# A change to a kernel

A Trainium2 kernel in Tile for eight cores. Each change is traced through the code before it is run; then its result is given, and at the end why.

## The inputs

From the reference program:

~~~python
kernel_name = 'mk_seq_preln_d1_jaxref_r2_9c740d'
~~~

The reference program's inputs, by name, type and shape, before any split over the cores:

~~~text
L0_attn_x: bfloat16 [8, 1024, 512]
L0_attn_W_DQ: bfloat16 [512, 128]
L0_attn_W_UQ: bfloat16 [128, 512]
L0_attn_W_QR: bfloat16 [128, 256]
L0_attn_W_DKV: bfloat16 [512, 128]
L0_attn_W_UK: bfloat16 [128, 512]
L0_attn_W_UV: bfloat16 [128, 512]
L0_attn_W_KR: bfloat16 [512, 16]
L0_attn_W_O: bfloat16 [512, 512]
L0_ffn_w_gate: bfloat16 [1408, 512]
L0_ffn_w_up: bfloat16 [1408, 512]
L0_ffn_w_down: bfloat16 [512, 1408]
~~~

## The kernel

This version passes the check below.

~~~python
import ml_dtypes
import numpy as np
from concourse import mybir
BF = mybir.dt.bfloat16
F32 = mybir.dt.float32
U16 = mybir.dt.uint16
U32 = mybir.dt.uint32
ALU = mybir.AluOpType
ACTF = mybir.ActivationFunctionType
AX = mybir.AxisListType
CORES = ("core_a", "core_b", "hbm")
S, D, H, DH, DR = 1024, 512, 16, 32, 16
SCALE = 1.0 / float(np.sqrt(np.float32(48.0)))
C80 = 80.0 * SCALE
def input_shard_spec():
    return {
        "L0_attn_x": (CORES, None, None),
        "L0_ffn_w_gate": ("hbm", ("core_a", "core_b")),
        "L0_ffn_w_up": ("hbm", ("core_a", "core_b")),
        "L0_ffn_w_down": (CORES, None),
    }
def _tables():
    inv = 10000.0 ** (-np.arange(0, DR, 2, dtype=np.float32) / DR)
    ang = np.arange(S, dtype=np.float32)[None, :] * inv[:, None]
    cos = np.repeat(np.cos(ang), 2, axis=0).astype(np.float32)
    sin = np.repeat(np.sin(ang), 2, axis=0).astype(np.float32)
    cs = np.concatenate([cos, sin], 0)
    tq = np.concatenate([np.ones((32, S), np.float32), cs] * 2, 0)
    selk = np.zeros((32, 128), np.float32)
    for d in range(16):
        for o in (32, 48, 96, 112):
            selk[d, o + d] = 1.0
            selk[16 + d, o + d] = 1.0
    ident = np.eye(128, dtype=np.float32)
    onehot = np.zeros((4, 128, 32), np.float32)
    sel = np.zeros((4, 128, 128), np.float32)
    for g in range(4):
        onehot[g, :, g] = 1.0
        if g == 0:
            onehot[g, :, 4:] = 1.0
        for r in range(4):
            sel[g, 32 * r + g, 32 * r:32 * r + 32] = 1.0
    bfc = np.zeros((128, 128 + 128 + 128 + 512), np.float32)
    bfc[:, 0:128] = ident
    bfc[:, 128:256] = np.tile(selk, (4, 1))
    bfc[:, 256:384] = onehot.transpose(1, 0, 2).reshape(128, 128)
    bfc[:, 384:896] = sel.transpose(1, 0, 2).reshape(128, 512)
    return tq, np.tile(cs, (4, 1)), bfc.astype(ml_dtypes.bfloat16)
def kernel(tc, ins, outs):
    nc = tc.nc
    out = outs[0]
    V, SC, G, PE = nc.vector, nc.scalar, nc.gpsimd, nc.tensor
    tq_np, cs_np, bfc_np = _tables()
    tq_d = nc.inline_tensor(tq_np)
    cs_d = nc.inline_tensor(cs_np)
    bfc_d = nc.inline_tensor(bfc_np)
    import contextlib
    with contextlib.ExitStack() as st:
        pool = lambda name, bufs: st.enter_context(tc.sbuf_pool(name=name, bufs=bufs))
        pp = lambda name, bufs: st.enter_context(tc.psum_pool(name=name, bufs=bufs))
        cst = pool("cst", 1)
        lnp = pool("lnp", 2)
        ppool = pool("pp", 4)
        fp = pool("fp", 2)
        ob_p = pool("ob", 2)
        ps_s = pp("ps_s", 2)
        ps_o = pp("ps_o", 1)
        ps_u = pp("ps_u", 1)
        ps_a = pp("ps_a", 1)
        ps_b = pp("ps_b", 1)
        wq1_cm = tc.sbuf_pool(name="wq1", bufs=1)
        wq1 = wq1_cm.__enter__()
        xt = cst.tile([128, 8, 512], BF, name="xt")
        xv = ins["L0_attn_x"][:, :, :].rearrange("o (t p) d -> p (o t) d", p=128)
        nc.sync.dma_start(out=xt[:, 0:2, :], in_=xv[:, 0:2, :])
        wdq = cst.tile([128, 4, 128], BF, name="wdq")
        wdkv = cst.tile([128, 4, 128], BF, name="wdkv")
        wkr0 = cst.tile([128, 4, 16], BF, name="wkr0")
        wuq0 = cst.tile([128, 512], BF, name="wuq0")
        wqr0 = cst.tile([128, 256], BF, name="wqr0")
        wuk0 = cst.tile([128, 512], BF, name="wuk0")
        wuv = cst.tile([128, 512], BF, name="wuv")
        wo = cst.tile([128, 4, 512], BF, name="wo")
        tq = cst.tile([128, S], F32, name="tq")
        cst32 = cst.tile([128, S], F32, name="cst32")
        bfc = cst.tile([128, 896], BF, name="bfc")
        kview = lambda n: ins[n][:, :].rearrange("(c p) m -> p c m", p=128)
        nc.scalar.dma_start(out=bfc[:], in_=bfc_d[:, :])
        nc.scalar.dma_start(out=wdq[:], in_=kview("L0_attn_W_DQ"))
        nc.scalar.dma_start(out=wdkv[:], in_=kview("L0_attn_W_DKV"))
        nc.gpsimd.dma_start(out=wkr0[:], in_=kview("L0_attn_W_KR"))
        nc.sync.dma_start(out=wuq0[:], in_=ins["L0_attn_W_UQ"][:, :])
        nc.sync.dma_start(out=wqr0[:], in_=ins["L0_attn_W_QR"][:, :])
        nc.sync.dma_start(out=wuk0[:], in_=ins["L0_attn_W_UK"][:, :])
        nc.sync.dma_start(out=wuv[:], in_=ins["L0_attn_W_UV"][:, :])
        nc.scalar.dma_start(out=cst32[:], in_=cs_d[:, :])
        nc.sync.dma_start(out=tq[:], in_=tq_d[:, :])
        wn = wq1.tile([128, 2112], BF, name="wn")
        gv = lambda n: ins[n][:, :].rearrange("(i p) k -> p i k", p=64)
        wn_g = wn[:, 0:1408].rearrange("p (i k) -> p i k", k=128)
        nc.sync.dma_start(out=wn_g[0:64], in_=gv("L0_ffn_w_gate"))
        nc.sync.dma_start(out=wn_g[64:128], in_=gv("L0_ffn_w_up"))
        nc.sync.dma_start(out=wn[0:64, 1408:2112], in_=ins["L0_ffn_w_down"][:, 0:704])
        nc.sync.dma_start(out=wn[64:128, 1408:2112], in_=ins["L0_ffn_w_down"][:, 704:1408])
        for c in range(1, 4):
            nc.sync.dma_start(out=xt[:, 2 * c:2 * c + 2, :], in_=xv[:, 2 * c:2 * c + 2, :])
        nc.sync.dma_start(out=wo[:], in_=kview("L0_attn_W_O"))
        ident = bfc[:, 0:128]
        selk = bfc[:, 128:256]
        onehot = lambda g: bfc[:, 256 + 32 * g:288 + 32 * g]
        sel = lambda g: bfc[:, 384 + 128 * g:512 + 128 * g]
        mhalf = cst.tile([128, 2], F32, name="mhalf")
        V.memset(mhalf[:], -0.5)
        wkr = cst.tile([128, 4, 32], BF, name="wkr")
        wqp = cst.tile([128, 16, 64], BF, name="wqp")
        wkp = cst.tile([128, 16, 64], BF, name="wkp")
        def swap_pairs(dst, src):
            d = dst.rearrange("p h (i t) -> p h i t", t=2)
            s = src.rearrange("p h (i t) -> p h i t", t=2)
            G.tensor_scalar_mul(out=d[:, :, :, 0], in0=s[:, :, :, 1], scalar1=-1.0)
            G.tensor_copy(out=d[:, :, :, 1], in_=s[:, :, :, 0])
        G.tensor_copy(out=wkr[:, :, 0:16], in_=wkr0[:])
        swap_pairs(wkr[:, :, 16:32], wkr0[:])
        G.tensor_copy(out=wqp[:, :, 0:32], in_=wuq0[:].rearrange("p (h d) -> p h d", d=32))
        qr0 = wqr0[:].rearrange("p (h d) -> p h d", d=16)
        G.tensor_copy(out=wqp[:, :, 32:48], in_=qr0)
        swap_pairs(wqp[:, :, 48:64], qr0)
        G.memset(wkp[:], 0.0)
        G.tensor_copy(out=wkp[:, :, 0:32], in_=wuk0[:].rearrange("p (h d) -> p h d", d=32))
        kT = cst.tile([128, 8, S], BF, name="kT")
        vS = cst.tile([128, 8, 512], BF, name="vS")
        qTs, x2s = [], []
        mine = wq1.tile([128, 2112], BF, name="mine")
        allw = cst.tile([128, 8, 2112], BF, name="allw")
        def ln_stats(src, tag):
            mv = lnp.tile([128, 2, 2], F32, name="mv" + tag)
            for t in range(2):
                stt = lnp.tile([128, 6], F32, name="st" + tag)
                V.bn_stats(out=stt[:], in_=src(t))
                V.bn_aggr(out=mv[:, t, :], in_=stt[:])
            ve = lnp.tile([128, 2], F32, name="ve" + tag)
            V.tensor_scalar_add(out=ve[:], in0=mv[:, :, 1], scalar1=1e-5)
            rs = lnp.tile([128, 2], F32, name="rs" + tag)
            G.tensor_tensor(out=rs[:], in0=ve[:], in1=mhalf[:], op=ALU.pow)
            return mv, rs
        def project(ci):
            c0 = 256 * ci
            mv, rs = ln_stats(lambda t: xt[:, 2 * ci + t, :], "1")
            xn = lnp.tile([128, 2, 512], BF, name="xn")
            xnT = lnp.tile([128, 4, 256], BF, name="xnT")
            pt = ps_a.tile([128, 4, 256], BF, name="pt", tag="a")
            for t in range(2):
                V.tensor_scalar(out=xn[:, t, :], in0=xt[:, 2 * ci + t, :], scalar1=mv[:, t, 0:1],
                                scalar2=rs[:, t:t + 1], op0=ALU.subtract, op1=ALU.mult)
                for c in range(4):
                    PE.transpose(pt[:, c, 128 * t:128 * t + 128], xn[:, t, 128 * c:128 * c + 128], ident)
            SC.copy(out=xnT[:], in_=pt[:])
            pc = ps_b.tile([128, 512], F32, name="pc", tag="b")
            for c in range(4):
                PE.matmul(pc[:, 0:256], wdq[:, c, :], xnT[:, c, :], start=(c == 0), stop=(c == 3))
            for c in range(4):
                PE.matmul(pc[:, 256:512], wdkv[:, c, :], xnT[:, c, :], start=(c == 0), stop=(c == 3))
            cT = lnp.tile([128, 512], BF, name="cT")
            SC.copy(out=cT[:], in_=pc[:])
            pk = ps_a.tile([128, 256], F32, name="pk", tag="a")
            for c in range(4):
                PE.matmul(pk[32 * c:32 * c + 32, :], wkr[:, c, :], xnT[:, c, :], start=True, stop=True)
            krp = lnp.tile([128, 256], BF, name="krp")
            V.tensor_tensor(out=krp[:], in0=pk[:], in1=cst32[:, c0:c0 + 256], op=ALU.mult)
            qT = lnp.tile([128, 8, 256], BF, name="qT")
            for pr in range(0, 8, 2):
                pq = ps_b.tile([128, 2, 256], F32, name="pq", tag="b")
                for z in range(2):
                    PE.matmul(pq[:, z, :], wqp[:, 2 * (pr + z):2 * (pr + z) + 2, :], cT[:, 0:256], start=True, stop=True)
                V.tensor_tensor(out=qT[:, pr:pr + 2, :], in0=pq[:],
                                in1=tq[:, c0:c0 + 256].unsqueeze(1).to_broadcast([128, 2, 256]), op=ALU.mult)
                pkk = ps_a.tile([128, 2, 256], F32, name="pkk", tag="a")
                for z in range(2):
                    PE.matmul(pkk[:, z, :], wkp[:, 2 * (pr + z):2 * (pr + z) + 2, :], cT[:, 256:512], start=True, stop=False)
                    PE.matmul(pkk[:, z, :], selk, krp[:], start=False, stop=True)
                SC.copy(out=kT[:, pr:pr + 2, c0:c0 + 256], in_=pkk[:])
            for t in range(2):
                pv = ps_b.tile([128, 512], F32, name="pv", tag="b")
                PE.matmul(pv[:], cT[:, 256 + 128 * t:384 + 128 * t], wuv[:], start=True, stop=True)
                SC.copy(out=vS[:, 2 * ci + t, :], in_=pv[:])
            qTs.append(qT)
        def attention(ci):
            qT = qTs[ci]
            psum_u = ps_u.tile([128, 256], F32, name="sums")
            osb = lnp.tile([128, 4, 256], BF, name="osb")
            oT = lnp.tile([128, 4, 256], BF, name="oT")
            for g in range(4):
                po = ps_o.tile([128, 256], F32, name="po")
                for u in range(ci + 1):
                    diag = u == ci
                    w = 384 if diag else 512
                    for pr in (2 * g, 2 * g + 1):
                        sp = ps_s.tile([128, 2, 512], F32, name="sp")
                        for jj in range(2):
                            j = 2 * u + jj
                            q0 = 128 if (diag and jj == 1) else 0
                            for a in range(2):
                                PE.matmul(sp[:, a, 256 * jj:256 * jj + 256 - q0],
                                          kT[64 * a:64 * a + 64, pr, 128 * j:128 * j + 128],
                                          qT[64 * a:64 * a + 64, pr, q0:256], start=True, stop=True)
                        pb = ppool.tile([128, 2, 512], BF, name="pb")
                        SC.activation(out=pb[:, :, 0:w], in_=sp[:, :, 0:w], func=ACTF.Exp, scale=SCALE)
                        if diag:
                            blk = pb[:, :, :].rearrange("p a (b q) -> p a b q", b=2)[:, :, :, 0:128]
                            G.affine_select(out=blk, in_=blk, pattern=[[0, 2], [0, 2], [1, 128]], base=0,
                                            channel_multiplier=-1, compare_op=ALU.is_ge, fill=0.0)
                        for jj in range(2):
                            j = 2 * u + jj
                            q0 = 128 if (diag and jj == 1) else 0
                            for a in range(2):
                                h = 2 * pr + a
                                r = h % 4
                                rhs = pb[:, a, 256 * jj:256 * jj + 256 - q0]
                                PE.matmul(po[32 * r:32 * r + 32, q0:256], vS[:, j, 32 * h:32 * h + 32], rhs,
                                          start=(j == 0), stop=(j == 2 * ci + 1), skip_group_check=True)
                                PE.matmul(psum_u[32 * r:32 * r + 32, q0:256], onehot(g), rhs,
                                          start=(j == 0 and g == 0), stop=(j == 2 * ci + 1 and g == 3), skip_group_check=True)
                SC.copy(out=osb[:, g, :], in_=po[:])
            rec = lnp.tile([128, 256], BF, name="rec")
            with nc.allow_low_precision(reason="softmax normaliser in bf16"):
                V.reciprocal(out=rec[:], in_=psum_u[:])
            for g in range(4):
                pbc = ps_a.tile([128, 256], F32, name="pbc", tag="a")
                PE.matmul(pbc[:], sel(g), rec[:], start=True, stop=True)
                V.tensor_tensor(out=oT[:, g, :], in0=pbc[:], in1=osb[:, g, :], op=ALU.mult)
            x2 = lnp.tile([128, 2, 512], F32, name="x2")
            for t in range(2):
                pw = ps_b.tile([128, 512], F32, name="pw", tag="b")
                for g in range(4):
                    PE.matmul(pw[:], oT[:, g, 128 * t:128 * t + 128], wo[:, g, :], start=(g == 0), stop=(g == 3))
                V.tensor_tensor(out=x2[:, t, :], in0=pw[:], in1=xt[:, 2 * ci + t, :], op=ALU.add)
            x2s.append(x2)
        def prep_weights():
            wq = wq1.tile([128, 2112], BF, name="wq")
            wscs = []
            for (f0, f1) in ((0, 1408), (1408, 2112)):
                n = f1 - f0
                nb = n // 16
                am = wq1.tile([128, nb], F32, name=f"wam{f0}")
                V.tensor_reduce(out=am[:], in_=wn[:, f0:f1].rearrange("p (b e) -> p b e", e=16), op=ALU.max, axis=AX.X,
                                apply_absolute_value=True)
                sc = wq1.tile([128, nb], F32, name=f"wsc{f0}")
                V.tensor_scalar(out=sc[:], in0=am[:], scalar1=1.0 / 6.0, scalar2=1e-12, op0=ALU.mult, op1=ALU.max)
                ri = wq1.tile([128, nb], F32, name=f"wri{f0}")
                V.reciprocal(out=ri[:], in_=sc[:])
                V.tensor_scalar_mul(out=ri[:], in0=ri[:], scalar1=1.0 - 2.0 ** -21)
                vt = wq1.tile([128, 1408], F32, name="wv")
                mt = wq1.tile([128, 1408], F32, name="wm")
                v, m = vt[:, 0:n], mt[:, 0:n]
                e16 = lambda t: t.rearrange("p (b e) -> p b e", e=16)
                V.tensor_tensor(out=e16(v), in0=e16(wn[:, f0:f1]), in1=ri[:].unsqueeze(2).to_broadcast([128, nb, 16]), op=ALU.mult)
                V.tensor_scalar(out=m.bitcast(U32), in0=v.bitcast(U32), scalar1=0x7F800000, scalar2=0x00400000,
                                op0=ALU.bitwise_and, op1=ALU.bitwise_or)
                V.tensor_scalar(out=m, in0=m, scalar1=1.5, scalar2=float(2 ** 22), op0=ALU.max, op1=ALU.mult)
                V.tensor_tensor(out=v, in0=v, in1=m, op=ALU.add)
                V.tensor_tensor(out=v, in0=v, in1=m, op=ALU.subtract)
                if f0 == 0:
                    V.tensor_tensor(out=wq[:, 0:1408].rearrange("p (i e b) -> p i b e", e=16, b=8),
                                    in0=v.rearrange("p (i b e) -> p i b e", e=16, b=8),
                                    in1=sc[:].rearrange("p (i b) -> p i b", b=8).unsqueeze(3).to_broadcast([128, 11, 8, 16]),
                                    op=ALU.mult)
                else:
                    V.tensor_tensor(out=wq[:, 1408:2112].rearrange("p (e b) -> p b e", e=16), in0=e16(v),
                                    in1=sc[:].unsqueeze(2).to_broadcast([128, 44, 16]), op=ALU.mult)
            for (i0, i1) in ((0, 6), (6, 11)):
                n = i1 - i0
                pw = ps_a.tile([128, 6, 128], BF, name="pwt", tag="a")
                for i in range(i0, i1):
                    PE.transpose(pw[:, i - i0, :], wq[:, 128 * i:128 * i + 128], ident)
                for gu in range(2):
                    src = pw[:, 0:n, 64 * gu:64 * gu + 64].rearrange("p i (b e) -> p i b e", e=16)
                    dst = mine[:, 704 * gu:704 * gu + 704].rearrange("p (e i b) -> p i b e", e=16, b=4)[:, i0:i1]
                    V.tensor_copy(out=dst, in_=src)
            wd = wq[:, 1408:2112]
            lo, hi = ident[0:64, 0:64], ident[64:128, 64:128]
            p0 = ps_a.tile([128, 6, 64], BF, name="pd0", tag="a")
            p1 = ps_b.tile([128, 6, 64], BF, name="pd1", tag="b")
            for q in range(5):
                PE.transpose(p0[:, q, :], wd[0:64, 128 * q:128 * q + 128], lo)
            PE.transpose(p0[0:64, 5, :], wd[0:64, 640:704], lo)
            for q in range(5):
                PE.transpose(p1[:, 1 + q, :], wd[64:128, 64 + 128 * q:192 + 128 * q], hi)
            PE.transpose(p1[64:128, 0, :], wd[64:128, 0:64], hi)
            md = mine[:, 1408:2112].rearrange("p (q m) -> p q m", m=64)
            V.tensor_copy(out=md[:, 0:5, :], in_=p0[:, 0:5, :])
            V.tensor_copy(out=md[0:64, 5, :], in_=p0[0:64, 5, :])
            V.tensor_copy(out=md[:, 6:11, :], in_=p1[:, 1:6, :])
            V.tensor_copy(out=md[64:128, 5, :], in_=p1[64:128, 0, :])
            with tc.collective(replica_groups=[list(range(8))], shared_outs=[allw[:]], sems=1) as cc:
                (rv,) = cc.sems
                cc.remote_dma_broadcast_einops(allw[:], mine[:], remote_sem=rv, repeat="R p f -> S p R f")
                cc.wait_inc(rv, 16, acquire=[allw[:]])
        def quant(h, o, b, tag, dst, mul):
            n = o * 16 * b
            hv = h.rearrange("p (o e b) -> p o e b", e=16, b=b)
            am = fp.tile([128, o, b], F32, name="am" + tag)
            V.tensor_reduce(out=am[:], in_=hv.rearrange("p o e b -> p o b e"), op=ALU.max, axis=AX.X,
                            apply_absolute_value=True)
            V.tensor_scalar(out=am[:], in0=am[:], scalar1=1.0 / 6.0, scalar2=1e-12 / mul, op0=ALU.mult, op1=ALU.max)
            sc = fp.tile([128, o, b], BF, name="sc" + tag)
            ri = fp.tile([128, o, b], BF, name="ri" + tag)
            V.tensor_scalar_mul(out=sc[:], in0=am[:], scalar1=mul)
            with nc.allow_low_precision(reason="block scale in bf16"):
                V.reciprocal(out=ri[:], in_=am[:])
            bc = lambda t: t.unsqueeze(2).to_broadcast([128, o, 16, b])
            q4 = lambda t: t.rearrange("p (o e b) -> p o e b", e=16, b=b)
            v = fp.tile([128, n], BF, name="v" + tag)
            m = fp.tile([128, n], BF, name="m" + tag)
            V.tensor_tensor(out=q4(v[:]), in0=hv, in1=bc(ri[:]), op=ALU.mult)
            V.tensor_scalar(out=m[:].bitcast(U16), in0=v[:].bitcast(U16), scalar1=0x7F80, scalar2=0x0040,
                            op0=ALU.bitwise_and, op1=ALU.bitwise_or)
            V.tensor_scalar(out=m[:], in0=m[:], scalar1=1.5, scalar2=64.0, op0=ALU.max, op1=ALU.mult)
            V.tensor_tensor(out=v[:], in0=v[:], in1=m[:], op=ALU.add)
            V.tensor_tensor(out=v[:], in0=v[:], in1=m[:], op=ALU.subtract)
            G.tensor_tensor(out=q4(dst), in0=q4(v[:]), in1=bc(sc[:]), op=ALU.mult)
        def ffn(ci):
            x2 = x2s[ci]
            mv, rs = ln_stats(lambda t: x2[:, t, :], "2")
            ob = ob_p.tile([128, 2, 512], BF, name="ob")
            for t in range(2):
                xn = fp.tile([128, 512], BF, name="xn2")
                V.tensor_scalar(out=xn[:].rearrange("p (c e b) -> p c b e", e=16, b=8),
                                in0=x2[:, t, :].rearrange("p (c b e) -> p c b e", e=16, b=8),
                                scalar1=mv[:, t, 0:1], scalar2=rs[:, t:t + 1], op0=ALU.subtract, op1=ALU.mult)
                xq = fp.tile([128, 512], BF, name="xq")
                quant(xn[:], 4, 8, "x", xq[:], 1.0)
                pt = ps_a.tile([128, 4, 128], BF, name="ptx", tag="a")
                for c in range(4):
                    PE.transpose(pt[:, c, :], xq[:, 128 * c:128 * c + 128], ident)
                xqT = fp.tile([128, 4, 128], BF, name="xqT")
                SC.copy(out=xqT[:], in_=pt[:])
                h = fp.tile([128, 1408], BF, name="h")
                for cc in range(4):
                    hf, o = cc // 2, 352 * (cc % 2)
                    pg = ps_a.tile([128, 352], F32, name="pg", tag="a")
                    pu = ps_b.tile([128, 352], F32, name="pu", tag="b")
                    for c in range(4):
                        PE.matmul(pg[:], xqT[:, c, :], allw[:, 2 * c + hf, o:o + 352], start=(c == 0), stop=(c == 3))
                    for c in range(4):
                        PE.matmul(pu[:], xqT[:, c, :], allw[:, 2 * c + hf, 704 + o:704 + o + 352], start=(c == 0), stop=(c == 3))
                    th = fp.tile([128, 352], BF, name="th")
                    SC.activation(out=th[:], in_=pg[:], func=ACTF.Tanh, scale=0.5)
                    us = fp.tile([128, 352], BF, name="us")
                    SC.copy(out=us[:], in_=pu[:])
                    V.scalar_tensor_tensor(out=th[:], in0=th[:], scalar=1.0, in1=pg[:], op0=ALU.add, op1=ALU.mult)
                    G.tensor_tensor(out=h[:, 352 * cc:352 * cc + 352], in0=th[:], in1=us[:], op=ALU.mult)
                hq = fp.tile([128, 1408], BF, name="hq")
                quant(h[:], 2, 44, "h", hq[:], 0.5)
                hT = fp.tile([128, 11, 128], BF, name="hT")
                for (q0, q1, ps, tg) in ((0, 6, ps_a, "a"), (6, 11, ps_b, "b")):
                    ph = ps.tile([128, 6, 128], BF, name="ph" + tg, tag=tg)
                    for q in range(q0, q1):
                        PE.transpose(ph[:, q - q0, :], hq[:, 128 * q:128 * q + 128], ident)
                    SC.copy(out=hT[:, q0:q1, :], in_=ph[:, 0:q1 - q0, :])
                pdn = ps_b.tile([128, 8, 64], F32, name="pdn", tag="b")
                for q in range(11):
                    PE.matmul(pdn[:], hT[:, q, :], allw[:, :, 1408 + 64 * q:1472 + 64 * q], start=(q == 0), stop=(q == 10))
                V.tensor_tensor(out=ob[:, t, :], in0=pdn[:].rearrange("p r m -> p (r m)"), in1=x2[:, t, :], op=ALU.add)
            ev = ev_p.tile([128, 8, 1024], BF, name="ev")
            with tc.collective(replica_groups=[list(range(8))], shared_outs=[ev[:]], sems=1) as cc:
                (rv,) = cc.sems
                cc.remote_dma_broadcast_einops(ev[:], ob[:].rearrange("p t d -> p (t d)"), remote_sem=rv, repeat="R p f -> S p R f")
                cc.wait_inc(rv, 16, acquire=[ev[:]])
            for t in range(2):
                r0 = 256 * ci + 128 * t
                nc.sync.dma_start(out=out[:, r0:r0 + 128, :].rearrange("r p d -> p r d"), in_=ev[:, :, 512 * t:512 * t + 512])
        project(0)
        prep_weights()
        wq1_cm.__exit__(None, None, None)
        ev_p = st.enter_context(tc.sbuf_pool(name="evp", bufs=1, reuse_waits="tile"))
        project(1)
        attention(0)
        project(2)
        attention(1)
        ffn(0)
        project(3)
        attention(2)
        ffn(1)
        attention(3)
        ffn(2)
        ffn(3)
~~~

## The check

Each version is built for the chip and then run in the instruction-level simulator with its race detector on. The run must end, and the outputs must be finite and agree with the reference within bounds. A version can fail by a data race, a semaphore race, a deadlock, NaN or inf, wrong values, a read of memory that it has not written, or a refusal by the build. The simulator fills memory that was never written with NaN and refuses most reads of bytes that still belong to an earlier tile. Tile gives a tile its slot at its first write; tiles of one tag take their slots in the order in which the code first writes them, while other ready work may be reordered; a deadlock over slots is found when the kernel is built.

## Change 1, to the kernel above

~~~diff
--- before.py
+++ after.py
@@ -145,96 +145,128 @@
             return mv, rs
         def project(ci):
             c0 = 256 * ci
-            mv, rs = ln_stats(lambda t: xt[:, 2 * ci + t, :], "1")
-            xn = lnp.tile([128, 2, 512], BF, name="xn")
-            xnT = lnp.tile([128, 4, 256], BF, name="xnT")
-            pt = ps_a.tile([128, 4, 256], BF, name="pt", tag="a")
-            for t in range(2):
-                V.tensor_scalar(out=xn[:, t, :], in0=xt[:, 2 * ci + t, :], scalar1=mv[:, t, 0:1],
-                                scalar2=rs[:, t:t + 1], op0=ALU.subtract, op1=ALU.mult)
+            L = {}
+            def p_ln():
+                mv, rs = ln_stats(lambda t: xt[:, 2 * ci + t, :], "1")
+                xn = lnp.tile([128, 2, 512], BF, name="xn")
+                for t in range(2):
+                    V.tensor_scalar(out=xn[:, t, :], in0=xt[:, 2 * ci + t, :], scalar1=mv[:, t, 0:1],
+                                    scalar2=rs[:, t:t + 1], op0=ALU.subtract, op1=ALU.mult)
+                L["xn"] = xn
+            def p_tr():
+                xnT = lnp.tile([128, 4, 256], BF, name="xnT")
+                pt = ps_a.tile([128, 4, 256], BF, name="pt", tag="a")
+                for t in range(2):
+                    for c in range(4):
+                        PE.transpose(pt[:, c, 128 * t:128 * t + 128], L["xn"][:, t, 128 * c:128 * c + 128], ident)
+                SC.copy(out=xnT[:], in_=pt[:])
+                L["xnT"] = xnT
+            def p_c():
+                xnT = L["xnT"]
+                pc = ps_b.tile([128, 512], F32, name="pc", tag="b")
                 for c in range(4):
-                    PE.transpose(pt[:, c, 128 * t:128 * t + 128], xn[:, t, 128 * c:128 * c + 128], ident)
-            SC.copy(out=xnT[:], in_=pt[:])
-            pc = ps_b.tile([128, 512], F32, name="pc", tag="b")
-            for c in range(4):
-                PE.matmul(pc[:, 0:256], wdq[:, c, :], xnT[:, c, :], start=(c == 0), stop=(c == 3))
-            for c in range(4):
-                PE.matmul(pc[:, 256:512], wdkv[:, c, :], xnT[:, c, :], start=(c == 0), stop=(c == 3))
-            cT = lnp.tile([128, 512], BF, name="cT")
-            SC.copy(out=cT[:], in_=pc[:])
-            pk = ps_a.tile([128, 256], F32, name="pk", tag="a")
-            for c in range(4):
-                PE.matmul(pk[32 * c:32 * c + 32, :], wkr[:, c, :], xnT[:, c, :], start=True, stop=True)
-            krp = lnp.tile([128, 256], BF, name="krp")
-            V.tensor_tensor(out=krp[:], in0=pk[:], in1=cst32[:, c0:c0 + 256], op=ALU.mult)
-            qT = lnp.tile([128, 8, 256], BF, name="qT")
-            for pr in range(0, 8, 2):
-                pq = ps_b.tile([128, 2, 256], F32, name="pq", tag="b")
-                for z in range(2):
-                    PE.matmul(pq[:, z, :], wqp[:, 2 * (pr + z):2 * (pr + z) + 2, :], cT[:, 0:256], start=True, stop=True)
-                V.tensor_tensor(out=qT[:, pr:pr + 2, :], in0=pq[:],
-                                in1=tq[:, c0:c0 + 256].unsqueeze(1).to_broadcast([128, 2, 256]), op=ALU.mult)
-                pkk = ps_a.tile([128, 2, 256], F32, name="pkk", tag="a")
-                for z in range(2):
-                    PE.matmul(pkk[:, z, :], wkp[:, 2 * (pr + z):2 * (pr + z) + 2, :], cT[:, 256:512], start=True, stop=False)
-                    PE.matmul(pkk[:, z, :], selk, krp[:], start=False, stop=True)
-                SC.copy(out=kT[:, pr:pr + 2, c0:c0 + 256], in_=pkk[:])
-            for t in range(2):
-                pv = ps_b.tile([128, 512], F32, name="pv", tag="b")
-                PE.matmul(pv[:], cT[:, 256 + 128 * t:384 + 128 * t], wuv[:], start=True, stop=True)
-                SC.copy(out=vS[:, 2 * ci + t, :], in_=pv[:])
-            qTs.append(qT)
+                    PE.matmul(pc[:, 0:256], wdq[:, c, :], xnT[:, c, :], start=(c == 0), stop=(c == 3))
+                for c in range(4):
+                    PE.matmul(pc[:, 256:512], wdkv[:, c, :], xnT[:, c, :], start=(c == 0), stop=(c == 3))
+                cT = lnp.tile([128, 512], BF, name="cT")
+                SC.copy(out=cT[:], in_=pc[:])
+                pk = ps_a.tile([128, 256], F32, name="pk", tag="a")
+                for c in range(4):
+                    PE.matmul(pk[32 * c:32 * c + 32, :], wkr[:, c, :], xnT[:, c, :], start=True, stop=True)
+                krp = lnp.tile([128, 256], BF, name="krp")
+                V.tensor_tensor(out=krp[:], in0=pk[:], in1=cst32[:, c0:c0 + 256], op=ALU.mult)
+                qT = lnp.tile([128, 8, 256], BF, name="qT")
+                qTs.append(qT)
+                L.update(cT=cT, krp=krp, qT=qT)
+            def p_q(pr):
+                def f():
+                    pq = ps_b.tile([128, 2, 256], F32, name="pq", tag="b")
+                    for z in range(2):
+                        PE.matmul(pq[:, z, :], wqp[:, 2 * (pr + z):2 * (pr + z) + 2, :], L["cT"][:, 0:256], start=True, stop=True)
+                    V.tensor_tensor(out=L["qT"][:, pr:pr + 2, :], in0=pq[:],
+                                    in1=tq[:, c0:c0 + 256].unsqueeze(1).to_broadcast([128, 2, 256]), op=ALU.mult)
+                return f
+            def p_k(pr):
+                def f():
+                    pkk = ps_a.tile([128, 2, 256], F32, name="pkk", tag="a")
+                    for z in range(2):
+                        PE.matmul(pkk[:, z, :], wkp[:, 2 * (pr + z):2 * (pr + z) + 2, :], L["cT"][:, 256:512], start=True, stop=False)
+                        PE.matmul(pkk[:, z, :], selk, L["krp"][:], start=False, stop=True)
+                    SC.copy(out=kT[:, pr:pr + 2, c0:c0 + 256], in_=pkk[:])
+                return f
+            def p_v(t):
+                def f():
+                    pv = (ps_b if t else ps_a).tile([128, 512], F32, name=f"pv{t}", tag="b" if t else "a")
+                    PE.matmul(pv[:], L["cT"][:, 256 + 128 * t:384 + 128 * t], wuv[:], start=True, stop=True)
+                    SC.copy(out=vS[:, 2 * ci + t, :], in_=pv[:])
+                return f
+            steps = [(p_ln, 0.0, 0.0, 0.0), (p_tr, 0.55, 1.0, 4.0), (p_c, 1.2, 0.5, 1.2)]
+            for i, pr in enumerate((0, 2, 4, 6)):
+                steps.append((p_q(pr), 0.3, 0.0, 0.9 if i == 0 else 0.2))
+                steps.append((p_k(pr), 0.55, 0.5, 0.2))
+                if i == 0:
+                    steps.append((p_v(0), 0.3, 0.5, 0.3))
+                    steps.append((p_v(1), 0.3, 0.5, 0.3))
+            return steps
         def attention(ci):
-            qT = qTs[ci]
-            psum_u = ps_u.tile([128, 256], F32, name="sums")
-            osb = lnp.tile([128, 4, 256], BF, name="osb")
-            oT = lnp.tile([128, 4, 256], BF, name="oT")
-            for g in range(4):
-                po = ps_o.tile([128, 256], F32, name="po")
-                for u in range(ci + 1):
-                    diag = u == ci
-                    w = 384 if diag else 512
-                    for pr in (2 * g, 2 * g + 1):
-                        sp = ps_s.tile([128, 2, 512], F32, name="sp")
-                        for jj in range(2):
-                            j = 2 * u + jj
-                            q0 = 128 if (diag and jj == 1) else 0
-                            for a in range(2):
-                                PE.matmul(sp[:, a, 256 * jj:256 * jj + 256 - q0],
-                                          kT[64 * a:64 * a + 64, pr, 128 * j:128 * j + 128],
-                                          qT[64 * a:64 * a + 64, pr, q0:256], start=True, stop=True)
-                        pb = ppool.tile([128, 2, 512], BF, name="pb")
-                        SC.activation(out=pb[:, :, 0:w], in_=sp[:, :, 0:w], func=ACTF.Exp, scale=SCALE)
-                        if diag:
-                            blk = pb[:, :, :].rearrange("p a (b q) -> p a b q", b=2)[:, :, :, 0:128]
-                            G.affine_select(out=blk, in_=blk, pattern=[[0, 2], [0, 2], [1, 128]], base=0,
-                                            channel_multiplier=-1, compare_op=ALU.is_ge, fill=0.0)
-                        for jj in range(2):
-                            j = 2 * u + jj
-                            q0 = 128 if (diag and jj == 1) else 0
-                            for a in range(2):
-                                h = 2 * pr + a
-                                r = h % 4
-                                rhs = pb[:, a, 256 * jj:256 * jj + 256 - q0]
+            units = [(g, u, pr) for g in range(4) for u in range(ci + 1) for pr in (2 * g, 2 * g + 1)]
+            A = {}
+            last = 2 * ci + 1
+            def qk(n):
+                g, u, pr = units[n]
+                qT = qTs[ci]
+                diag = u == ci
+                w = 384 if diag else 512
+                sp = ps_s.tile([128, 2, 512], F32, name="sp")
+                for jj in range(2):
+                    j = 2 * u + jj
+                    q0 = 128 if (diag and jj == 1) else 0
+                    for a in range(2):
+                        PE.matmul(sp[:, a, 256 * jj:256 * jj + 256 - q0],
+                                  kT[64 * a:64 * a + 64, pr, 128 * j:128 * j + 128],
+                                  qT[64 * a:64 * a + 64, pr, q0:256], start=True, stop=True)
+                pb = ppool.tile([128, 2, 512], BF, name="pb")
+                SC.activation(out=pb[:, :, 0:w], in_=sp[:, :, 0:w], func=ACTF.Exp, scale=SCALE)
+                if diag:
+                    blk = pb[:, :, :].rearrange("p a (b q) -> p a b q", b=2)[:, :, :, 0:128]
+                    G.affine_select(out=blk, in_=blk, pattern=[[0, 2], [0, 2], [1, 128]], base=0,
+                                    channel_multiplier=-1, compare_op=ALU.is_ge, fill=0.0)
+                A[n] = pb
+            def av(n):
+                g, u, pr = units[n]
+                diag = u == ci
+                pb = A.pop(n)
+                if n == 0:
+                    A["u"] = ps_u.tile([128, 256], F32, name="sums")
+                    A["osb"] = lnp.tile([128, 4, 256], BF, name="osb")
+                if u == 0 and pr == 2 * g:
+                    A["po"] = ps_o.tile([128, 256], F32, name="po")
+                po, pu = A["po"], A["u"]
+                for jj in range(2):
+                    j = 2 * u + jj
+                    q0 = 128 if (diag and jj == 1) else 0
+                    for what in range(2):
+                        for a in range(2):
+                            h = 2 * pr + a
+                            r = h % 4
+                            rhs = pb[:, a, 256 * jj:256 * jj + 256 - q0]
+                            if what == 0:
                                 PE.matmul(po[32 * r:32 * r + 32, q0:256], vS[:, j, 32 * h:32 * h + 32], rhs,
-                                          start=(j == 0), stop=(j == 2 * ci + 1), skip_group_check=True)
-                                PE.matmul(psum_u[32 * r:32 * r + 32, q0:256], onehot(g), rhs,
-                                          start=(j == 0 and g == 0), stop=(j == 2 * ci + 1 and g == 3), skip_group_check=True)
-                SC.copy(out=osb[:, g, :], in_=po[:])
-            rec = lnp.tile([128, 256], BF, name="rec")
-            with nc.allow_low_precision(reason="softmax normaliser in bf16"):
-                V.reciprocal(out=rec[:], in_=psum_u[:])
-            for g in range(4):
-                pbc = ps_a.tile([128, 256], F32, name="pbc", tag="a")
-                PE.matmul(pbc[:], sel(g), rec[:], start=True, stop=True)
-                V.tensor_tensor(out=oT[:, g, :], in0=pbc[:], in1=osb[:, g, :], op=ALU.mult)
-            x2 = lnp.tile([128, 2, 512], F32, name="x2")
-            for t in range(2):
-                pw = ps_b.tile([128, 512], F32, name="pw", tag="b")
-                for g in range(4):
-                    PE.matmul(pw[:], oT[:, g, 128 * t:128 * t + 128], wo[:, g, :], start=(g == 0), stop=(g == 3))
-                V.tensor_tensor(out=x2[:, t, :], in0=pw[:], in1=xt[:, 2 * ci + t, :], op=ALU.add)
-            x2s.append(x2)
+                                          start=(j == 0), stop=(j == last), skip_group_check=True)
+                            else:
+                                PE.matmul(pu[32 * r:32 * r + 32, q0:256], onehot(g), rhs,
+                                          start=(j == 0 and g == 0), stop=(j == last and g == 3), skip_group_check=True)
+                if u == ci and pr == 2 * g + 1:
+                    SC.copy(out=A["osb"][:, g, :], in_=po[:])
+                if n == len(units) - 1:
+                    usb = lnp.tile([128, 256], F32, name="usb")
+                    SC.copy(out=usb[:], in_=pu[:])
+                    rec = lnp.tile([128, 256], BF, name="rec")
+                    with nc.allow_low_precision(reason="softmax normaliser in bf16"):
+                        V.reciprocal(out=rec[:], in_=usb[:])
+                    recs[ci] = (rec, A["osb"])
+            return units, qk, av
+        recs = {}
         def prep_weights():
             wq = wq1.tile([128, 2112], BF, name="wq")
             wscs = []
@@ -319,68 +351,197 @@
             V.tensor_tensor(out=v[:], in0=v[:], in1=m[:], op=ALU.subtract)
             G.tensor_tensor(out=q4(dst), in0=q4(v[:]), in1=bc(sc[:]), op=ALU.mult)
         def ffn(ci):
-            x2 = x2s[ci]
-            mv, rs = ln_stats(lambda t: x2[:, t, :], "2")
-            ob = ob_p.tile([128, 2, 512], BF, name="ob")
-            for t in range(2):
-                xn = fp.tile([128, 512], BF, name="xn2")
-                V.tensor_scalar(out=xn[:].rearrange("p (c e b) -> p c b e", e=16, b=8),
-                                in0=x2[:, t, :].rearrange("p (c b e) -> p c b e", e=16, b=8),
-                                scalar1=mv[:, t, 0:1], scalar2=rs[:, t:t + 1], op0=ALU.subtract, op1=ALU.mult)
-                xq = fp.tile([128, 512], BF, name="xq")
-                quant(xn[:], 4, 8, "x", xq[:], 1.0)
-                pt = ps_a.tile([128, 4, 128], BF, name="ptx", tag="a")
-                for c in range(4):
-                    PE.transpose(pt[:, c, :], xq[:, 128 * c:128 * c + 128], ident)
-                xqT = fp.tile([128, 4, 128], BF, name="xqT")
-                SC.copy(out=xqT[:], in_=pt[:])
-                h = fp.tile([128, 1408], BF, name="h")
-                for cc in range(4):
+            F = {}
+            base = 256 * ci
+            def bcast(g):
+                def f():
+                    rec, osb = recs[ci]
+                    if g == 0:
+                        F["oT"] = lnp.tile([128, 4, 256], BF, name="oT")
+                        F["x2"] = lnp.tile([128, 2, 512], F32, name="x2")
+                        F["ob"] = ob_p.tile([128, 2, 512], BF, name="ob")
+                    ps, tg = ((ps_a, "a"), (ps_b, "b"))[g % 2]
+                    pbc = ps.tile([128, 256], F32, name="pbc" + tg, tag=tg)
+                    PE.matmul(pbc[:], sel(g), rec[:], start=True, stop=True)
+                    V.tensor_tensor(out=F["oT"][:, g, :], in0=pbc[:], in1=osb[:, g, :], op=ALU.mult)
+                return f
+            def wout(t):
+                def f():
+                    ps, tg = ((ps_a, "a"), (ps_b, "b"))[t]
+                    pw = ps.tile([128, 512], F32, name="pw" + tg, tag=tg)
+                    for g in range(4):
+                        PE.matmul(pw[:], F["oT"][:, g, 128 * t:128 * t + 128], wo[:, g, :], start=(g == 0), stop=(g == 3))
+                    V.tensor_tensor(out=F["x2"][:, t, :], in0=pw[:], in1=xt[:, 2 * ci + t, :], op=ALU.add)
+                    if t == 1:
+                        x2 = F["x2"]
+                        mv, rs = ln_stats(lambda t: x2[:, t, :], "2")
+                        for t2 in range(2):
+                            xn = fp.tile([128, 512], BF, name="xn2")
+                            V.tensor_scalar(out=xn[:].rearrange("p (c e b) -> p c b e", e=16, b=8),
+                                            in0=x2[:, t2, :].rearrange("p (c b e) -> p c b e", e=16, b=8),
+                                            scalar1=mv[:, t2, 0:1], scalar2=rs[:, t2:t2 + 1], op0=ALU.subtract, op1=ALU.mult)
+                            xq = fp.tile([128, 512], BF, name="xq")
+                            quant(xn[:], 4, 8, "x", xq[:], 1.0)
+                            F["xq", t2] = xq
+                return f
+            def xtr(t):
+                def f():
+                    pt = ps_a.tile([128, 4, 128], BF, name="ptx", tag="a")
+                    for c in range(4):
+                        PE.transpose(pt[:, c, :], F["xq", t][:, 128 * c:128 * c + 128], ident)
+                    xqT = fp.tile([128, 4, 128], BF, name="xqT")
+                    SC.copy(out=xqT[:], in_=pt[:])
+                    F["xqT", t] = xqT
+                    F["h", t] = fp.tile([128, 1408], BF, name="h")
+                    F["hq", t] = fp.tile([128, 1408], BF, name="hq")
+                return f
+            def gate(t, cc):
+                def f():
                     hf, o = cc // 2, 352 * (cc % 2)
                     pg = ps_a.tile([128, 352], F32, name="pg", tag="a")
+                    for c in range(4):
+                        PE.matmul(pg[:], F["xqT", t][:, c, :], allw[:, 2 * c + hf, o:o + 352], start=(c == 0), stop=(c == 3))
+                    th = fp.tile([128, 352], BF, name="th")
+                    SC.activation(out=th[:], in_=pg[:], func=ACTF.Tanh, scale=0.5)
+                    V.scalar_tensor_tensor(out=th[:], in0=th[:], scalar=1.0, in1=pg[:], op0=ALU.add, op1=ALU.mult)
+                    F["th"] = th
+                return f
+            def up(t, cc):
+                def f():
+                    hf, o = cc // 2, 352 * (cc % 2)
                     pu = ps_b.tile([128, 352], F32, name="pu", tag="b")
                     for c in range(4):
-                        PE.matmul(pg[:], xqT[:, c, :], allw[:, 2 * c + hf, o:o + 352], start=(c == 0), stop=(c == 3))
-                    for c in range(4):
-                        PE.matmul(pu[:], xqT[:, c, :], allw[:, 2 * c + hf, 704 + o:704 + o + 352], start=(c == 0), stop=(c == 3))
-                    th = fp.tile([128, 352], BF, name="th")
-                    SC.activation(out=th[:], in_=pg[:], func=ACTF.Tanh, scale=0.5)
+                        PE.matmul(pu[:], F["xqT", t][:, c, :], allw[:, 2 * c + hf, 704 + o:704 + o + 352], start=(c == 0), stop=(c == 3))
                     us = fp.tile([128, 352], BF, name="us")
                     SC.copy(out=us[:], in_=pu[:])
-                    V.scalar_tensor_tensor(out=th[:], in0=th[:], scalar=1.0, in1=pg[:], op0=ALU.add, op1=ALU.mult)
-                    G.tensor_tensor(out=h[:, 352 * cc:352 * cc + 352], in0=th[:], in1=us[:], op=ALU.mult)
-                hq = fp.tile([128, 1408], BF, name="hq")
-                quant(h[:], 2, 44, "h", hq[:], 0.5)
-                hT = fp.tile([128, 11, 128], BF, name="hT")
-                for (q0, q1, ps, tg) in ((0, 6, ps_a, "a"), (6, 11, ps_b, "b")):
-                    ph = ps.tile([128, 6, 128], BF, name="ph" + tg, tag=tg)
-                    for q in range(q0, q1):
-                        PE.transpose(ph[:, q - q0, :], hq[:, 128 * q:128 * q + 128], ident)
-                    SC.copy(out=hT[:, q0:q1, :], in_=ph[:, 0:q1 - q0, :])
-                pdn = ps_b.tile([128, 8, 64], F32, name="pdn", tag="b")
-                for q in range(11):
-                    PE.matmul(pdn[:], hT[:, q, :], allw[:, :, 1408 + 64 * q:1472 + 64 * q], start=(q == 0), stop=(q == 10))
-                V.tensor_tensor(out=ob[:, t, :], in0=pdn[:].rearrange("p r m -> p (r m)"), in1=x2[:, t, :], op=ALU.add)
-            ev = ev_p.tile([128, 8, 1024], BF, name="ev")
-            with tc.collective(replica_groups=[list(range(8))], shared_outs=[ev[:]], sems=1) as cc:
-                (rv,) = cc.sems
-                cc.remote_dma_broadcast_einops(ev[:], ob[:].rearrange("p t d -> p (t d)"), remote_sem=rv, repeat="R p f -> S p R f")
-                cc.wait_inc(rv, 16, acquire=[ev[:]])
+                    G.tensor_tensor(out=F["h", t][:, 352 * cc:352 * cc + 352], in0=F["th"][:], in1=us[:], op=ALU.mult)
+                    if cc % 2 == 1:
+                        sl = slice(704 * hf, 704 * hf + 704)
+                        quant(F["h", t][:, sl], 1, 44, "h", F["hq", t][:, sl], 0.5)
+                return f
+            def htr(t):
+                def f():
+                    hq = F["hq", t]
+                    hT = fp.tile([128, 11, 128], BF, name="hT")
+                    for (q0, q1, ps, tg) in ((0, 5, ps_a, "a"), (5, 11, ps_b, "b")):
+                        ph = ps.tile([128, 6, 128], BF, name="ph" + tg, tag=tg)
+                        for q in range(q0, q1):
+                            PE.transpose(ph[:, q - q0, :], hq[:, 128 * q:128 * q + 128], ident)
+                        SC.copy(out=hT[:, q0:q1, :], in_=ph[:, 0:q1 - q0, :])
+                    F["hT", t] = hT
+                return f
+            def down(t):
+                def f():
+                    ps, tg = ((ps_a, "a"), (ps_b, "b"))[t]
+                    pdn = ps.tile([128, 8, 64], F32, name="pdn" + tg, tag=tg)
+                    for q in range(11):
+                        PE.matmul(pdn[:], F["hT", t][:, q, :], allw[:, :, 1408 + 64 * q:1472 + 64 * q], start=(q == 0), stop=(q == 10))
+                    V.tensor_tensor(out=F["ob"][:, t, :], in0=pdn[:].rearrange("p r m -> p (r m)"), in1=F["x2"][:, t, :], op=ALU.add)
+                return f
+            def send():
+                ev = ev_p.tile([128, 8, 1024], BF, name="ev")
+                with tc.collective(replica_groups=[list(range(8))], shared_outs=[ev[:]], sems=1) as cc:
+                    (rv,) = cc.sems
+                    cc.remote_dma_broadcast_einops(ev[:], F["ob"][:].rearrange("p t d -> p (t d)"), remote_sem=rv, repeat="R p f -> S p R f")
+                    cc.wait_inc(rv, 16, acquire=[ev[:]])
+                for t in range(2):
+                    r0 = base + 128 * t
+                    nc.sync.dma_start(out=out[:, r0:r0 + 128, :].rearrange("r p d -> p r d"), in_=ev[:, :, 512 * t:512 * t + 512])
+            st_ = [(bcast(0), 0.14, 0.0, 2.6)] + [(bcast(g), 0.14, 0.0, 0.35) for g in (1, 2, 3)]
+            st_ += [(wout(0), 1.1, 0.0, 0.8), (wout(1), 1.1, 0.0, 0.2)]
             for t in range(2):
-                r0 = 256 * ci + 128 * t
-                nc.sync.dma_start(out=out[:, r0:r0 + 128, :].rearrange("r p d -> p r d"), in_=ev[:, :, 512 * t:512 * t + 512])
-        project(0)
-        prep_weights()
-        wq1_cm.__exit__(None, None, None)
-        ev_p = st.enter_context(tc.sbuf_pool(name="evp", bufs=1, reuse_waits="tile"))
-        project(1)
-        attention(0)
-        project(2)
-        attention(1)
-        ffn(0)
-        project(3)
-        attention(2)
-        ffn(1)
-        attention(3)
-        ffn(2)
-        ffn(3)
+                st_.append((xtr(t), 0.3, 0.5, 9.5 if t == 0 else 0.0))
+                for cc in range(4):
+                    st_.append((gate(t, cc), 0.74, 0.35, 0.8 if cc == 0 else 0.0))
+                    st_.append((up(t, cc), 0.74, 0.35, 0.0))
+            for t in range(2):
+                st_.append((htr(t), 0.75, 1.3, 3.0 if t == 0 else 2.0))
+                st_.append((down(t), 2.95, 0.0, 1.6))
+            st_.append((send, 0.0, 0.0, 2.5))
+            return st_
+        def emit_all():
+            now, act = 0.0, 0.0
+            lag = 2
+            P = {0: project(0), 1: project(1), 2: project(2), 3: project(3)}
+            pready = {0: 0.0}
+            F, fready = {}, {}
+            astate = []
+            ci, n = 0, 0
+            att_ = attention(0)
+            done_units = []
+            started = -1
+            for k in range(2):
+                for (fn, pe, ac, gap) in P.pop(k):
+                    fn()
+                    now += pe
+                if k == 0:
+                    prep_weights()
+                    wq1_cm.__exit__(None, None, None)
+                    opened.append(st.enter_context(tc.sbuf_pool(name="evp", bufs=1, reuse_waits="tile")))
+            pq, ptime = [], 0.0
+            total = len(att_[0])
+            def a_step():
+                nonlocal ci, n, att_, now, act, pq
+                units, qk, av = att_
+                if n == 0 and ci + 2 in P:
+                    pq += P.pop(ci + 2)
+                if n < len(units):
+                    qk(n)
+                    act = max(act, now) + 0.92
+                    now += 0.27
+                pend.append((att_, n, ci))
+                n += 1
+                if len(pend) > lag:
+                    pop_av()
+                if n == len(units):
+                    if ci == 3:
+                        while pend:
+                            pop_av()
+                    ci += 1
+                    n = 0
+                    att_ = attention(ci) if ci < 4 else None
+            def pop_av():
+                nonlocal now
+                (un, _, av), m, c = pend.pop(0)
+                av(m)
+                now += 0.54
+                if m == len(un) - 1:
+                    F[c] = ffn(c)
+                    fready[c] = now + F[c][0][3]
+            pend = []
+            while att_ is not None or F or pq:
+                if att_ is not None and act - now < 0.4:
+                    a_step()
+                    continue
+                if pq and (ptime <= now or att_ is None):
+                    fn, pe, ac, gap = pq.pop(0)
+                    fn()
+                    now += pe
+                    act = max(act, now) + ac
+                    ptime = now + (pq[0][3] if pq else 0.0) + 0.3
+                    continue
+                cand = [c for c in sorted(F) if fready[c] <= now]
+                if cand:
+                    c = cand[0]
+                    fn, pe, ac, gap = F[c].pop(0)
+                    fn()
+                    now += pe
+                    act = max(act, now) + ac
+                    if F[c]:
+                        fready[c] = now + F[c][0][3]
+                    else:
+                        del F[c]
+                    continue
+                if att_ is not None and act - now < 1.6:
+                    a_step()
+                    continue
+                nxt = [fready[c] for c in F] + ([ptime] if pq else []) + ([act - 0.3] if att_ is not None else [])
+                now = max(now + 0.01, min(nxt))
+        opened = []
+        class _EvPool:
+            def tile(self, *a, **k):
+                return opened[0].tile(*a, **k)
+        ev_p = _EvPool()
+        E = mybir.EngineType
+        with tc.manual_schedule(engines={E.PE, E.Activation, E.DVE, E.Pool}):
+            emit_all()
~~~

### Trace

1. Hunks in order.
 - `project` becomes a list of steps (`p_ln` to `p_v`) with cost numbers. It uses lnp tags `xn`, `xnT`, `cT`, `krp`, `qT` (two slots each) and PSUM tags "a" and "b" (one slot each). `pv` for t=0 moves to "a".
 - `attention` is split into `qk(n)` and `av(n)`. The loop over `what` encloses `a`. New `usb` copies `psum_u` before the reciprocal.
 - `ffn` becomes a list of steps; the normaliser broadcast and the W_O product move into it. Both `xq` tiles are now written in `wout(1)`. The `h` quantisation is done in halves, and the 6/5 split of `hT` becomes 5/6.
 - `emit_all` interleaves the lists by a cost model, under `tc.manual_schedule(engines={E.PE, E.Activation, E.DVE, E.Pool})`.
 - `ev_p` becomes a wrapper over a pool opened after `prep_weights`.

2. PSUM. `sp` is [128,2,512] F32, two banks, times two slots: 4. `po`, `sums`, "a" and "b" are one bank each: 8 in all. Each step that takes "a" or "b" also emits the reader of that tile, so no such tile outlives its step in emission order. This closes.

3. Accumulation. Does the `what`/`a` order break a group? For one `pr` the two values of `a` give different `r = h % 4`, so they are different quadrants. For g=0, pr 0 and 1 cover r=0..3, and `start=(j == 0 and g == 0)` opens each quadrant of `sums` once over all 256 columns, before the j=1 write. The Trainium skill's PSUM page makes the zero region bank × quadrant, so the groups stay independent. Closed.

4. Half quantisation. `quant(F["h", t][:, sl], 1, 44, ...)` covers 704 = 1·16·44 columns, the same layout as one `o` of the earlier call. It runs after the columns of cc=0,1 or cc=2,3 are written. `htr` takes q 0..4 into "a" and 5..10 (six) into "b", both within [128,6,128]. Closed. `usb` adds 2 KiB, while the `vh` and `mh` tiles halve.

5. Slots under a fixed order. With PE, Activation, DVE and Pool emitted in a manual order, a tile's first write must not wait on a reader emitted behind it on the same chain. Tiles that outlive a step are `qT`, `rec`, `osb`, `x2`, `xq`, `xqT`, `h`, `hq`, `th`. The order follows from running the `while` loop with its constants.

6. First trips. One `project` sums `pe` to 5.75, so now=11.50, act=0. qk(0) of attention 0 queues project 2; act=12.42, now=11.77. `p_ln` runs, ptime=16.07. Then come qk1..qk4: now=14.47, act=16.10. Time jumps to 15.80; qk5 gives now=16.61. `p_tr` gives now=17.16, act=18.16, ptime=18.66. qk6 and qk7 end attention 0 at now=18.78, act=20.00.

7. Question: does the third `qT` overwrite the first too early? `p_c` of project 2 comes at 18.78, and its first `p_q` at 21.60, after qk7 of attention 0. All readers of qT 0 are emitted earlier. Closed.

8. Attention 1. `p_c` leaves now=19.98. The last av of attention 0 runs at 21.60, so `fready[0]` = 24.20. Interleaving continues: bcast(0) of ffn 0 leaves now=24.51, bcast(1) 25.76, bcast(2) 27.01, bcast(3) 28.51. `wout(0)` leaves now=32.89. Attention 1's last qk is at now=38.05, act=38.41.

9. Question: does attention 2 start before project 2 has ended? `p_k(6)` is still queued when qk(0) of attention 2 is emitted. That unit has pr=0. pr=6 is first needed at g=3, unit 18. `p_k(6)` is emitted right after qk(0), leaving now=39.41. Closed.

10. `wout(1)` of ffn 0 follows: now=40.51. It writes the first two tiles of tag `xq` (`fp`, `bufs=2`): call them X00 and X01. Its next step has gap 9.5, so `fready[0]`=50.01. X00 is read by `xtr(0)`, X01 by `xtr(1)`, eight gate/up steps later.

11. Meanwhile qk1 and qk2 of attention 2 pop the last av of attention 1: now=42.13, `fready[1]`=44.73. The bcasts of ffn 1 leave now=45.51, 46.46, 47.41, 48.91, with `p_tr` of project 3 before the last. qk10 gives now=49.72, when `fready[1]`=49.71 and `fready[0]`=50.01 is not reached. So `wout(0)` of ffn 1 runs: now=50.82, `fready[1]`=51.02.

12. qk11..qk14 give now=54.06, act=54.50. `p_c` of project 3 gives now=55.26, act=55.76, ptime=56.46. Candidates are 0 and 1; `c = cand[0]` picks ffn 0 `xtr(0)`: now=55.56, act=56.26, `fready[0]`=56.36 (gap 0.8 before the first gate).
 Next trip: act−now=0.70, not under 0.4; ptime 56.46 is ahead; `cand` holds only ffn 1, since 51.02 ≤ 55.56. So `wout(1)` of ffn 1 is emitted here, before any gate of ffn 0.

13. Is that harmful? It writes the third and fourth `xq`: X10 takes X00's slot, whose reader `xtr(0)` has been emitted. X11 needs X01's slot, whose only reader is `xtr(1)` of ffn 0, not yet emitted. X11's writer is `G.tensor_tensor(out=q4(dst), ...)`, on Pool.

14. Could PE still reach `xtr(1)` while Pool stands there? Every `up(0, cc)` of ffn 0 needs Pool: `G.tensor_tensor(out=F["h", t]..., in0=F["th"][:], in1=us[:])`. These lie behind the blocked Pool write. Tags `th` and `us` have two slots. The tiles of cc=0 and cc=1 fill them; the cc=2 `th` and `us` writes on ScalarE wait for the Pool product of cc=0. The manual order holds ScalarE and Pool to the order of emission, so nothing later passes. `pg` of cc=2 then stays in the single slot of "a", so PE cannot pass cc=3's `pg`, nor write `ptx` in `xtr(1)`, which also uses "a".

15. The cycle is closed: X11 on Pool waits for `xtr(1)` on PE; `xtr(1)` waits for "a"; "a" waits for ScalarE's tanh of ffn 0; that waits for a `th` slot; that slot waits for a Pool product queued behind X11's write. No data value or timing enters, since the order is fixed at build time by the Python cost numbers.

16. Remaining places. `x2`, `oT` and `ob` hold two generations, and a third (ffn 2) could hit the same kind of wait, but later. `th` is one live tile per ffn. `ev` has one slot, written and read within `send`. `usb` and `rec` are written before they are read. `opened` is filled before any `send`.

17. Weighing: steps 2 to 4, 7 and 9 close. Step 15 is certain if the manual order holds on Pool and ScalarE, and it is met while the schedule is formed. The forecast is a slot deadlock on tag `xq`, found by the build. The residual doubt is an arithmetic slip in steps 6 to 12; the slack in step 12 (0.8 for the gap, 0.3 above the 0.4 limit) is moderate.

Verdict before the run: it deadlocks (chance of passing: 9 in 100).

### Result

The version deadlocked.

~~~text
concourse.bass_interp.DeadlockException: Deadlock detected!
Tile xq_1320 (needed by I-1335, InstTensorTensor from kernel.py::352) is waiting for a slot of tag 'xq' (without tag= or offset=, a tile's tag is its name) of pool 'fp' (bufs=2); all of that tag's slots are held by xq_1302, xq_983.
If the tiles on a line above must be live at the same time, raise bufs= for their tag or give some of them another tag.
Core 0, ins I-1374, InstTensorScalarAffineSelect from kernel.py::232 deadlocked waiting for instruction I-1335, InstTensorTensor from kernel.py::352 to start in instruction I-1374
Core 0, ins I-1390, InstTensorScalarAffineSelect from kernel.py::232 deadlocked waiting for instruction I-1374, InstTensorScalarAffineSelect from kernel.py::232 to start in instruction I-1390
Core 0, ins I-1410, InstMatmult from kernel.py::254 deadlocked waiting for instruction I-1374, InstTensorScalarAffineSelect from kernel.py::232 to complete in instruction I-1410
Core 0, ins I-1411, InstMatmult from kernel.py::254 deadlocked waiting for instruction I-1374, InstTensorScalarAffineSelect from kernel.py::232 to complete in instruction I-1411
Core 0, ins I-1411, InstMatmult from kernel.py::254 deadlocked waiting for instruction I-1410, InstMatmult from kernel.py::254 to start in instruction I-1411
Core 0, ins I-1412, InstMatmult from kernel.py::257 deadlocked waiting for instruction I-1374, InstTensorScalarAffineSelect from kernel.py::232 to complete in instruction I-1412
Core 0, ins I-1412, InstMatmult from kernel.py::257 deadlocked waiting for instruction I-1411, InstMatmult from kernel.py::254 to start in instruction I-1412
Core 0, ins I-1413, InstMatmult from kernel.py::257 deadlocked waiting for instruction I-1374, InstTensorScalarAffineSelect from kernel.py::232 to complete in instruction I-1413
Core 0, ins I-1413, InstMatmult from kernel.py::257 deadlocked waiting for instruction I-1412, InstMatmult from kernel.py::257 to start in instruction I-1413
[cut]
~~~

## Trying a fix

Steps 10 to 15 found this: xq_1320 is X11, held off by X10 (xq_1302) and X01 (xq_983). Its Pool write I-1335 precedes the `affine_select` I-1374. The repair must keep one ffn's `wout(1)` from preceding the previous ffn's `xtr(1)`; the message is cut.

~~~diff
--- before.py
+++ after.py
@@ -521,5 +521,5 @@
                     ptime = now + (pq[0][3] if pq else 0.0) + 0.3
                     continue
-                cand = [c for c in sorted(F) if fready[c] <= now]
+                cand = [c for c in sorted(F) if fready[c] <= now and (c == min(F) or (c == min(F) + 1 and len(F[c]) > 24))]
                 if cand:
                     c = cand[0]
~~~

Of 29 steps, the next ffn emits only five, through `wout(0)`, until the older one is sent, so `xq`, `th`, `xqT` and `hq` serve one ffn; `x2` and `oT` serve two. Memory is unchanged. Ffn 1's broadcasts still precede attention 3's `osb`. Recounting puts `p_q(0)` and both `p_v` before attention 3. Doubts are the later `p_k` positions and the collectives under a fixed Pool order, which the deadlock hid. Chance of passing: 82 in 100.

The patched version passed the check.

The run confirms that holding back `wout(1)` removes the cycle for the check; the patched version was not run on a chip. The first line, "Steps 10 to 15 found this", claims too much: step 11 miscounts, and PE stops at the matmul I-1410, which waits for the mask I-1374 behind I-1335 on Pool, before the chain of steps 14 and 15. "The repair must keep" is too strict as well: the message also names more slots, or another tag, as a repair. The condition orders more than `xq` needs: it waits for `send`, not `xtr(1)`, and gives up overlap between ffns after `wout(0)`. Its cut-off of 24 was not tested alone.

## Why change 1 failed

The rule comes from the message and the emission order: a cycle closes when a tag has no free slot, and the reader that would free one is emitted later, on an engine with a fixed order, behind work that waits for the blocked write. Before the change no manual schedule fixed the order, and each `xq` was transposed right after it was written.

On a chip. The build stops while the instructions are being ordered, so no program exists and nothing reaches a chip.

The trace in hindsight. The forecast of a deadlock was right. Steps 12 and 13 decided it, and the order they rest on holds: `xtr(0)` of ffn 0, then `wout(1)` of ffn 1, with `xtr(1)` of ffn 0 still to come. Step 11 is false: "qk1 and qk2 of attention 2 pop the last av" – qk1 alone does, at now=41.32, so `fready[1]`=43.92, not 44.73. The bcasts leave 44.70, 45.65, 46.60 and 47.55; `p_tr` follows the fourth; `wout(0)` leaves 50.01 with `fready[1]`=50.21, and qk10 comes after it at 50.82. Step 12 inherits this: qk10..qk13 give 53.25 and 53.69, `p_c` leaves 54.45, `xtr(0)` 54.75; the difference 0.70 stands. Steps 14 and 15 follow a chain that the run never reaches ("that waits for a `th` slot"): by recount the second matmul group of the first masked unit of g=2 in attention 2 is emitted before any gate. Step 5's list of tiles that outlive a step is too short: `xn`, `xnT`, `cT`, `krp`, `pb`, `po`, `sums`, `oT`, `hT` and `ob` do so too, though none of them is the tile in the message. The arithmetic slip that step 17 feared did occur, but it left the deciding order as it was. The third generation in step 16 is kept out in the patched version, whose condition admits only the oldest ffn and the first five steps of the next.

To carry over. Where a manual schedule interleaves two instances of a step list, list for each tag the tiles written ahead of their readers, and check that no first write finds every slot taken while the reader that would free one is emitted behind work which that write holds back.
